# A change to a kernel

A Trainium2 kernel in raw Bass for eight cores. Each change is traced through the code before it is run; then its result is given, and at the end why.

## The inputs

From the reference program:

~~~python
kernel_name = 'mk_flamingo_gated_d4_seqx_r8_8def96'
~~~

The reference program's inputs, by name, type and shape, before any split over the cores:

~~~text
x: float32 [64, 64, 128]
ctx_768: float32 [64, 64, 96]
mask_BxS2_bk0: bool [64, 64]
g_xattn: float32 [4]
g_ffn: float32 [4]
L0_xattn_q_w: float32 [128, 128]
L0_xattn_q_b: float32 [128]
L0_xattn_k_w: float32 [96, 128]
L0_xattn_k_b: float32 [128]
L0_xattn_v_w: float32 [96, 128]
L0_xattn_v_b: float32 [128]
L0_xattn_ln_g: float32 [128]
L0_xattn_ln_b: float32 [128]
L0_xattn_tln_g: float32 [96]
L0_xattn_tln_b: float32 [96]
L0_ffn_gate_weight: float32 [32, 128]
L0_ffn_e_score_correction_bias: float32 [32]
L0_ffn_experts_gate_up: float32 [32, 128, 128]
L0_ffn_experts_down: float32 [32, 128, 64]
L0_ffn_shared_gate_w: float32 [128, 128]
L0_ffn_shared_up_w: float32 [128, 128]
L0_ffn_shared_down_w: float32 [128, 128]
L1_xattn_Wq: float32 [128, 128]
L1_xattn_bq: float32 [128]
L1_xattn_Wk: float32 [96, 128]
L1_xattn_bk: float32 [128]
L1_xattn_Wv: float32 [96, 128]
L1_xattn_bv: float32 [128]
L1_xattn_Wo: float32 [128, 128]
L1_xattn_bo: float32 [128]
L1_ffn_router_w: float32 [8, 128]
L1_ffn_experts_bias: float32 [8]
L1_ffn_w1: float32 [8, 128, 256]
L1_ffn_w3: float32 [8, 128, 256]
L1_ffn_w2: float32 [8, 256, 128]
L1_ffn_sw1: float32 [1, 128, 256]
L1_ffn_sw3: float32 [1, 128, 256]
L1_ffn_sw2: float32 [1, 256, 128]
L2_xattn_Wq: float32 [128, 512]
L2_xattn_Wk: float32 [96, 512]
L2_xattn_Wv: float32 [96, 512]
L2_xattn_Wo: float32 [512, 128]
L2_xattn_bo: float32 [128]
L2_ffn_gate_w: float32 [8, 128]
L2_ffn_w1: float32 [8, 128, 128]
L2_ffn_w2: float32 [8, 128, 128]
L2_ffn_w3: float32 [8, 128, 128]
L2_ffn_w1s: float32 [1, 128, 128]
L2_ffn_w2s: float32 [1, 128, 128]
L2_ffn_w3s: float32 [1, 128, 128]
L3_xattn_ln_x_g: float32 [96]
L3_xattn_ln_x_b: float32 [96]
L3_xattn_ln_l_g: float32 [128]
L3_xattn_ln_l_b: float32 [128]
L3_xattn_qn_g: float32 [64]
L3_xattn_kn_g: float32 [64]
L3_xattn_Wq: float32 [128, 128]
L3_xattn_Wkv: float32 [256, 96]
L3_xattn_Wlkv: float32 [256, 128]
L3_xattn_Wo: float32 [128, 128]
L3_xattn_bo: float32 [128]
L3_ffn_router_w: float32 [4, 128]
L3_ffn_rn_g: float32 [128]
L3_ffn_rn_b: float32 [128]
L3_ffn_w1: float32 [4, 128, 256]
L3_ffn_ln_g: float32 [4, 256]
L3_ffn_ln_b: float32 [4, 256]
L3_ffn_w2: float32 [4, 256, 128]
L3_ffn_on_g: float32 [128]
L3_ffn_on_b: float32 [128]
~~~

## The kernel

This version passes the check below. Parts that the changes do not touch are left out, as marked.

~~~python
import concourse.bass as bass
from concourse import mybir
from contextlib import ExitStack
F32 = mybir.dt.float32
F32R = mybir.dt.float32r
U8 = mybir.dt.uint8
I32 = mybir.dt.int32
ALU = mybir.AluOpType
ACT = mybir.ActivationFunctionType
AX = mybir.AxisListType
CORES = 8
P = 128
SEQS, SEQ, D, DC = 64 // CORES, 64, 128, 96
TILES = SEQS * SEQ // P
COLS = TILES * P
EPS = 1e-5
A0, F0, A1, F1, A2, F2, A3, F3 = PHASES = range(8)
# ... lines 18 to 25 left out
EXPERTS = {F0: 32, F1: 8, F2: 8, F3: 4}
TOP = {F0: 6, F1: 2, F2: 2, F3: 2}
SHARED = {F0: 1, F1: 2, F2: 1}
CHUNKS = {F0: 17, F1: 18, F2: 9}
AHEAD = {F0: 5, F1: 5, F2: 0}
# ... lines 31 to 35 left out
ROUTER_AT = {F0: slice(0, 32), F1: slice(32, 40), F2: slice(40, 48), F3: slice(48, 52)}
# ... lines 37 to 41 left out
PIECES = {F0: 4, F1: 3, F2: 2}
# ... lines 43 to 71 left out
        K = allocate(nc, ctx, A, out)
# ... lines 73 to 91 left out
ROUTE_STEPS = {F0: 33, F1: 18, F2: 19, F3: 24}
def allocate(nc, ctx, A, out):
    K = Kernel()
    K.A, K.out = A, out
    def sb(name, shape, dt=F32):
        return ctx.enter_context(nc.sbuf_tensor(name, shape, dt))
# ... lines 98 to 104 left out
    K.ln_steps = signal("ln_steps", LN_STEPS)
    K.factors = signal("factors", per(1, *PHASES) | {F3: 2})
    K.y_ready = signal("y_ready", per(1, *PHASES))
    K.yT_psum = signal("yT_psum", per(1, A0, F0, A1, F1, F2, F3))
    K.yT_ready = signal("yT_ready", per(1, A0, F0, A1, F1, F2, F3))
    K.x_done = signal("x_done", per(T, *PHASES))
    K.q_psum = signal("q_psum", per(1, A0, A1))
    K.q_ready = signal("q_ready", per(1, A0, A1))
    K.k_psum = signal("k_psum", per(1, A0, A1))
    K.k_ready = signal("k_ready", per(1, A0, A1))
    K.v_psum = signal("v_psum", per(1, A0, A1))
    K.v_ready = signal("v_ready", per(1, A0, A1))
    K.ctx_psum = signal("ctx_psum", {A2: 8, A3: 2})
    K.ctx_read = signal("ctx_read", {A2: 8, A3: 2})
    K.front_psum = signal("front_psum", {A2: 5, A3: 8})
    K.front_read = signal("front_read", {A2: 5, A3: 8})
    K.kbd_ready = signal("kbd_ready", per(T, A0, A1))
    K.s_psum = signal("s_psum", per(T, *ATTENTION))
    K.max_steps = signal("max_steps", {A0: T, A1: 2 * T, A2: T, A3: 2 * T})
    K.shift_ready = signal("shift_ready", per(T, *ATTENTION))
    K.probs_ready = signal("probs_ready", per(T, *ATTENTION))
    K.pT_psum = signal("pT_psum", per(T, *ATTENTION))
    K.pT_ready = signal("pT_ready", per(T, *ATTENTION))
    K.av_psum = signal("av_psum", per(T, *ATTENTION))
    K.sum_steps = signal("sum_steps", per(T, *ATTENTION))
    K.out_ready = signal("out_ready", per(T, *ATTENTION))
    K.oT_psum = signal("oT_psum", per(T, A1, A2, A3))
    K.oT_ready = signal("oT_ready", per(T, A1, A2, A3))
    K.proj_psum = signal("proj_psum", per(T, A1, A2, A3))
    K.res_steps = signal("res_steps", per(T, *ATTENTION))
    K.squares = signal("squares", {A3: T})
    K.rms_steps = signal("rms_steps", {A3: 2 * T})
    K.rms_ready = signal("rms_ready", {A3: T})
    K.qk_normed = signal("qk_normed", {A3: T})
    K.maskbias = signal("maskbias", {A3: 1})
    K.v_made = signal("v_made", {A3: 2})
    routed = {p: CHUNKS[p] - SHARED[p] for p in CHUNKS}
    K.g_psum = signal("g_psum", CHUNKS | {F3: 2 * T})
    K.u_psum = signal("u_psum", CHUNKS)
    K.c_psum = signal("c_psum", {F0: routed[F0], F1: EXPERTS[F1], F2: routed[F2]})
    K.y_high = signal("y_high", per(1, *CHUNKS))
    K.y_low = signal("y_low", per(1, *CHUNKS))
    K.up_high = signal("up_high", CHUNKS)
    K.up_low = {"pool": signal("up_low_pool", {p: pool_splits(p, up_split_at) for p in CHUNKS}),
                "dve": signal("up_low_dve", {p: CHUNKS[p] - pool_splits(p, up_split_at) for p in CHUNKS})}
    K.down_high = signal("down_high", CHUNKS)
    K.down_low = {"pool": signal("down_low_pool", {p: pool_splits(p, down_split_at) for p in CHUNKS}),
                  "dve": signal("down_low_dve", {p: CHUNKS[p] - pool_splits(p, down_split_at) for p in CHUNKS})}
    K.c_read = signal("c_read", {F2: routed[F2]})
    K.scaled_g = signal("scaled_g", {F2: routed[F2]})
    K.silu_ready = signal("silu_ready", CHUNKS)
    K.prod_made = signal("prod_made", CHUNKS)
    K.hid_made = signal("hid_made", CHUNKS)
    K.hid_high = signal("hid_high", CHUNKS)
    by_vector = {p: sum(hidden_low_by_vector(p, j) for j in range(CHUNKS[p])) for p in CHUNKS}
    K.hid_low = {"pool": signal("hid_low_pool", {p: CHUNKS[p] - by_vector[p] for p in CHUNKS}),
                 "dve": signal("hid_low_dve", by_vector)}
    K.hid_ready = signal("hid_ready", {F3: Q3})
    K.down_done = signal("down_done", CHUNKS | {F3: E3})
    K.dt_ready = signal("dt_ready", per(T, *CHUNKS))
    K.outT_psum = signal("outT_psum", per(T, *CHUNKS))
    K.logits_psum = signal("logits_psum", per(1, *EXPERTS))
    K.logits_ready = signal("logits_ready", {F0: 1})
    K.exp_ready = signal("exp_ready", per(1, F1, F2, F3))
    K.route_steps = signal("route_steps", ROUTE_STEPS)
    K.cw_psum = signal("cw_psum", per(1, *CHUNKS))
    K.cw_steps = signal("cw_steps", per(1, *CHUNKS))
    K.cwT_ready = signal("cwT_ready", per(1, *CHUNKS))
    K.sq_ready = signal("sq_ready", {F3: T})
    K.var_steps = signal("var_steps", {F3: T})
    K.z_ready = signal("z_ready", {F3: T})
    K.zT_psum = signal("zT_psum", {F3: Q3})
    K.mix_steps = signal("mix_steps", {F3: E3})
    K.onorm_steps = signal("onorm_steps", {F3: 2 * T + 2})
    K.scale_steps = signal("scale_steps", {F3: 1})
    K.ctx_loaded = once("ctx_loaded")
    K.ctxT_loaded = once("ctxT_loaded")
    K.x_loaded = once("x_loaded")
    K.params_loaded = once("params_loaded")
    K.first_weights = once("first_weights")
    K.weights_loaded = once("weights_loaded")
    K.mask_loaded = once("mask_loaded")
    K.experts_loaded = {p: once(f"experts_loaded_{p}") for p in EXPERTS}
    K.stored = once("stored")
    K.v_moved = once("v_moved")
    K.ctx_steps = once("ctx_steps")
    K.ctx_factors = once("ctx_factors")
    K.ctxn_ready = once("ctxn_ready")
    K.cT_psum = once("cT_psum")
    K.cT_ready = once("cT_ready")
    K.const_steps = once("const_steps")
    K.gates_ready = once("gates_ready")
    K.fill = once("fill")
    K.sel_ready = once("sel_ready")
    K.w3_steps = once("w3_steps")
    K.rinv_ready = once("rinv_ready")
    K.sel_steps = once("sel_steps")
    K.bias3_psum = once("bias3_psum")
    K.X = sb("X", [P, TILES, D])
    K.mask_words = sb("mask_words", [P, TILES, SEQ // 4], I32)
    K.mask = K.mask_words[:, :, :].bitcast(U8)
    K.ident = sb("ident", [P, P])
    K.cols = sb("cols", [P, N_COLUMNS])
    K.rows = sb("rows", [P, N_ROWS])
    K.router = sb("router", [P, 52])
    K.logit_bias3 = sb("logit_bias3", [P, E3])
    K.w_first = sb("w_first", [P, D])
    K.w_first_c = sb("w_first_c", [DC, 2 * D])
    K.w_x = sb("w_x", [P, 14 * D])
    K.w_c = sb("w_c", [DC, 12 * D])
    K.ctx = sb("ctx", [P, TILES, DC])
    K.ctxn = sb("ctxn", [P, TILES, DC])
    K.cT = {A0: sb("cT_first", [DC, COLS]), A1: sb("ctxT", [DC, COLS]), A3: sb("cT_last", [DC, COLS])}
    K.cT[A2] = K.cT[A1]
    K.yT = sb("yT", [P, COLS])
    K.yt = sb("yt", [P, TILES, D])
    K.stats = sb("stats", [P, TILES, 6])
    K.mv = sb("mv", [P, TILES, 2])
    K.rstd = sb("rstd", [P, 4, TILES])
    K.minus_half = sb("minus_half", [P, 32])
    K.cstats = sb("cstats", [P, TILES, 6])
    K.cmv = sb("cmv", [P, TILES, 2])
    K.crstd = sb("crstd", [P, 2, TILES])
# ... lines 228 to 236 stand in the diff
    at = CHUNKS[F2] * 3 * P
    K.raw = {F0: raw[:, :], F1: raw1[:, :], F2: raw[:, 0:at]}
    K.w1 = raw[:, at:at + E3 * HID3].rearrange("p (e h) -> p e h", e=E3)
    K.w2 = raw[:, at + E3 * HID3:at + 2 * E3 * HID3].rearrange("p (c d) -> p c d", c=Q3)
    K.up_ring = sb("up_ring", [P, RING, 2, 2 * P], F32R)
    K.down_ring = sb("down_ring", [P, RING, 2, P], F32R)
    K.attn = sb("attn", [P, 10820])
    K.work = sb("work", [P, 15 * COLS])
    K.split = sb("split", [P, 6 * COLS], F32R)
    K.ps = ctx.enter_context(nc.psum_tensor("ps", [P, 8, 512], F32))
    K.bank = [K.ps[:, i, :] for i in range(8)]
    K.col = {n: K.cols[:, i:i + 1] for i, n in enumerate(COLUMNS)}
    at = len(COLUMNS)
    K.ln3_g, K.ln3_b = K.cols[:, at:at + Q3], K.cols[:, at + Q3:at + 2 * Q3]
    K.row = {n: K.rows[:, i * D:(i + 1) * D] for i, n in enumerate(ROWS)}
    at = len(ROWS) * D
    K.ebias0, K.ebias1 = K.rows[:, at:at + 32], K.rows[:, at + 32:at + 40]
    K.gates = K.rows[:, at + 40:at + 48]
    K.rcol = {p: K.router[:, at] for p, at in ROUTER_AT.items()}
    x, c = K.w_x[:, :], K.w_c[:, :]
    K.w = {
        A0: {"q": K.w_first[:, :], "k": K.w_first_c[:, 0:D], "v": K.w_first_c[:, D:2 * D]},
        A1: {"q": x[:, 0:D], "o": x[:, D:2 * D], "k": c[:, 0:D], "v": c[:, D:2 * D]},
        A2: {"q": x[:, 2 * D:6 * D], "o": x[:, 6 * D:10 * D].rearrange("p (c n) -> p c n", c=PAIRS2),
             "k": c[:, 2 * D:6 * D], "v": c[:, 6 * D:10 * D]},
        A3: {"qkv": x[:, 10 * D:13 * D], "o": x[:, 13 * D:14 * D], "kv": c[:, 10 * D:12 * D]},
    }
    K.v = {p: carve(K, p) for p in PHASES}
    return K
class Views:
    def __init__(self):
        self.at = {}
    def take(self, place, *shape):
        n = 1
        for x in shape:
            n *= x
        at = self.at.get(id(place), 0)
        self.at[id(place)] = at + n
        v = place[:, at:at + n]
        assert v.shape[1] == n, (at, n)
        names = " ".join("abcde"[:len(shape)])
        if len(shape) > 1:
            v = v.rearrange(f"p ({names}) -> p {names}", **{n: x for n, x in zip("abcde", shape)})
        return v
def carve(K, p):
    V = Views()
    a, w, r = K.attn, K.work, K.split
    T = TILES
    if p in (A0, A1):
        V.qz = V.take(a, 2, T, P)
        V.vd = V.take(a, T, GROUP, 2, 2, DH + 1)
        V.zeroed = (0, V.at[id(a)])
        V.diag = V.take(a, GROUP)
        V.ksel = V.take(a, 2, T, SEQ)
        V.kbd = [V.take(a, 2, GROUP, SEQ) for _ in range(2)]
        V.probs = [V.take(a, HEADS, SEQ) for _ in range(2)]
        V.pT = [V.take(a, GROUP, P) for _ in range(2)]
        V.out = V.take(a, T, D)
        V.outT = V.take(a, COLS)
        V.res = V.take(a, T, D)
        V.max = V.take(a, 2, HEADS)
        V.rsum = V.take(a, HEADS)
    if p == A2:
        V.k = V.take(a, PAIRS2, COLS)
        V.vd = V.take(a, T, 2, PAIRS2, DH2 + 1)
        V.q = V.take(a, PAIRS2, COLS)
        V.out = V.take(a, T, PAIRS2, 2, DH2)
        V.v = V.out.rearrange("p t j h d -> p t (j h d)")
        V.probs = [V.take(a, PAIRS2, 2, SEQ) for _ in range(2)]
        V.pT = [V.take(a, PAIRS2, P) for _ in range(2)]
        V.outT = [V.take(w, PAIRS2, P) for _ in range(2)]
        V.res = V.take(a, T, D)
        V.max = V.take(a, 2, 2, PAIRS2)
        V.rsum = V.take(a, 2, PAIRS2)
    if p == A3:
        V.raw = V.take(a, T, 5, D)
        V.vd = V.take(a, T, 2, 2, DH2 + 1)
        V.sq = V.take(a, T, 3, D)
        V.ss = V.take(a, T, 3, 2)
        V.rms = V.take(a, T, 3, 2)
        V.normed = V.take(a, 3, T, D)
        V.q = V.take(a, COLS)
# ... lines 319 to 323 left out
        V.outT = V.take(w, COLS)
# ... lines 325 to 327 left out
    if p in CHUNKS:
        V.silu = [V.take(w, COLS) for _ in range(2)]
        V.hid = [V.take(w, COLS) for _ in range(2)]
        V.dt = V.take(w, COLS)
        V.prod = [V.take(w, COLS) for _ in range(AHEAD[p] or 3)]
        if p == F2:
            V.scaled = [V.take(w, COLS) for _ in range(2)]
            V.c = [V.take(w, COLS) for _ in range(2)]
        V.hid_hi = [V.take(r, COLS) for _ in range(2)]
        V.hid_lo = [V.take(r, COLS) for _ in range(2)]
        V.y_hi = V.take(r, COLS)
        V.y_lo = V.take(r, COLS)
    if p == F3:
        V.z = V.take(w, T, E3 * HID3)
        V.hid = [V.take(w, COLS) for _ in range(4)]
# ... lines 343 to 355 left out
def sync_program(nc, sp, K):
# ... lines 357 to 379 left out
    load_experts(F1)
# ... lines 381 to 1069 left out
def expert_of(p, r):
    return r // 2 if p == F1 else r
# ... lines 1072 to 1124 left out
def experts_tensor(nc, pe, K, p):
# ... lines 1126 to 1143 left out
    def combine(r):
# ... lines 1145 to 1152 left out
        mm(bank[C_BANKS[r % 2]], K.sel[p][:, r, :], K.cwT[p][:, :], start=True, stop=True).then_inc(K.c_psum.sem, 1)
# ... lines 1154 to 1163 left out
    def context(i):
        if p == F0 and i == 0:
            small_context_tensor(nc, pe, K, A1)
        elif p == F1 and i < 4:
# ... lines 1168 to 1170 left out
    def context_read():
        if p == F0:
            pe.wait_ge(K.v_ready.sem, K.v_ready.value(A1, 1))
        elif p == F1:
# ... lines 1175 to 1207 left out
def experts_scalar(nc, act, K, p):
# ... lines 1209 to 1231 left out
    def context(i):
        if p == F0 and i == 1:
            small_context_scalar(nc, act, K, A1)
        elif p == F1 and i < 4:
# ... lines 1236 to 1272 left out
def experts_pool(nc, pool, K, p):
    V = K.v[p]
    if p == F1:
# ... lines 1276 to 1291 left out
def experts_vector(nc, dve, K, p):
# ... lines 1293 to 1330 left out
    def weights_split():
        E = 32 if p == F0 else 8
        cwT = K.cwT[p]
# ... lines 1334 to 1336 left out
        dve.tensor_copy(cwT[0:E, :], r_bank[0:E, :]).then_inc(K.cw_steps.sem, 1)
        dve.wait_ge(K.cw_steps.sem, K.cw_steps.value(p, 1))
        dve.tensor_tensor(cwT[32:32 + E, :], r_bank[0:E, :], cwT[0:E, :].bitcast(F32), ALU.subtract)\
# ... lines 1340 to 1385 left out
R1_STEPS = {F1: 7, F2: 3, F3: 4}
ROUTE_PARTS = {F0: 8, F1: 3, F2: 1, F3: 1}
ROUTE_AT = {F0: (0, 0, 0, 1, 1, 2, 2, 3), F1: (0, 0, 0)}
def route_views(K, p):
    R = Kernel()
    E = 32 if p == F0 else 8
    R.E, at = E, 0
# ... lines 1393 to 1410 left out
    R.best, R.tmp, R.d, R.e, R.sel, R.cw = (take(TILES, n) for n in (8, E, E, E, E, E))
# ... lines 1412 to 1443 left out
def route_first(nc, dve, K, p, bank):
# ... lines 1445 to 1451 left out
    if p == F1:
# ... lines 1453 to 1474 left out
def route_second(nc, dve, K, p, steps, part):
# ... lines 1476 to 1506 left out
    elif p == F0 and part == 4:
        top_marks(nc, dve, R, steps, R.sel, R.masked, R.best[:, :, k - 1:k], 32)
    elif p == F0 and part == 5:
        top_ranks(nc, dve, R, steps, 32)
    elif p == F0 and part == 6:
        top_pick(nc, dve, R, steps, R.sel, 32, k)
        dve.tensor_tensor(R.d, R.score, R.sel, ALU.mult).then_inc(steps.sem, steps.one())
# ... lines 1514 to 1516 left out
    elif p == F1 and part == 0:
        top_marks(nc, dve, R, steps, R.sel, R.score, R.best[:, :, k - 1:k], 8)
    elif p == F1 and part == 1:
        top_ranks(nc, dve, R, steps, 8)
        top_pick(nc, dve, R, steps, R.sel, 8, k)
    elif p == F1:
        dve.wait_ge(K.exp_ready.sem, K.exp_ready.value(p, 1))
        dve.tensor_tensor(R.tmp, R.e, R.sel, ALU.mult).then_inc(steps.sem, steps.one())
        dve.wait_ge(steps.sem, steps.value())
        over_sum(R.cw, R.tmp, 0.0, 1.0)
    else:
# ... lines 1528 to 1530 left out
        top_marks(nc, dve, R, steps, R.sel, R.masked, R.best[:, :, k - 1:k], 8)
        top_ranks(nc, dve, R, steps, 8)
        top_pick(nc, dve, R, steps, R.sel, 8, k)
        if p == F2:
            dve.tensor_tensor(R.cw, R.masked, R.sel, ALU.mult).then_inc(steps.sem, steps.one())
        else:
            dve.tensor_tensor(R.biased, R.masked, R.sel, ALU.mult).then_inc(steps.sem, steps.one())
# ... lines 1538 to 1621 left out
    dve.tensor_copy(V.rn_b, K.col["rn_b"].to_broadcast([P, P])).then_inc(K.w3_steps, 1)
    dve.tensor_scalar(K.rows[:, 4 * D:6 * D], K.rows[:, 4 * D:6 * D], K.gates[:, 7:8], None, ALU.mult)\
        .then_inc(K.w3_steps, 1)
def l3_experts_vector(nc, dve, K):
    p = F3
    V = K.v[p]
    def variance(t):
        dve.wait_ge(K.sq_ready.sem, K.sq_ready.value(p, t + 1))
        if t >= 2:
            dve.wait_ge(K.rinv_ready, t - 1)
        dve.tensor_scalar(V.var[:, t % 2, :], V.ss[:, t % 2, :], 1.0 / HID3, EPS, ALU.mult, ALU.add)\
            .then_inc(K.var_steps.sem, 1)
    def normed(t):
        dve.wait_ge(K.rinv_ready, t + 1)
        for e in range(E3):
            last = dve.tensor_scalar(V.z[:, t, e * HID3:(e + 1) * HID3], hidden3(K, t, e),
                                     V.rinv[:, t % 2, e:e + 1], None, ALU.mult)
        last.then_inc(K.z_ready.sem, 1)
    def mix(e):
        dve.wait_ge(K.down_done.sem, K.down_done.value(p, e + 1))
        if e:
            dve.wait_ge(K.mix_steps.sem, K.mix_steps.value(p, e))
        for t in range(TILES):
            out, c = K.bank[D3_BANKS[e % 2]][:, t * D:(t + 1) * D], V.cw[:, t, e:e + 1]
            if e == 0:
                last = dve.tensor_scalar(V.mixed[:, t, :], out, c, None, ALU.mult)
            else:
                last = dve.scalar_tensor_tensor(out=V.mixed[:, t, :], in0=out, scalar=c, in1=V.mixed[:, t, :],
                                                op0=ALU.mult, op1=ALU.add)
        last.then_inc(K.mix_steps.sem, 1)
    dve.wait_ge(K.bias3_psum, 1)
    dve.tensor_copy(K.logit_bias3[:, :], K.bank[R3_BANK][:, 0:E3]).then_inc(K.w3_steps, 1)
    dve.tensor_scalar(K.rcol[F3], K.rcol[F3], K.col["rn_g"], None, ALU.mult).then_inc(K.w3_steps, 1)
    dve.wait_ge(K.w3_steps, W3_PREPARED + 2)
    variance(0)
    for t in range(TILES):
        if t + 1 < TILES:
            variance(t + 1)
        normed(t)
        if t == 1:
            steps = route_first(nc, dve, K, p, K.bank[R3_BANK])
    route_second(nc, dve, K, p, steps, 0)
    dve.wait_ge(steps.sem, steps.value())
    dve.wait_ge(K.y_ready.sem, K.y_ready.value(p, 1))
    dve.tensor_tensor(K.X[:, :, :], K.X[:, :, :], K.row["on_b"].unsqueeze(1).to_broadcast([P, TILES, D]), ALU.add)\
        .then_inc(K.scale_steps.sem, 1)
    for e in range(E3):
        mix(e)
    dve.wait_ge(K.mix_steps.sem, K.mix_steps.value(p, E3))
    osteps = Steps(K.onorm_steps, p)
    row_stats(nc, dve, lambda t: V.mixed[:, t, :], K.cstats, K.cmv, K.crstd, osteps)
    for t in range(TILES):
        last = dve.scalar_tensor_tensor(out=V.onorm[:, t, :], in0=V.mixed[:, t, :], scalar=K.cmv[:, t, 0:1],
                                        in1=K.row["on_g"], op0=ALU.subtract, op1=ALU.mult)
    last.then_inc(osteps.sem, osteps.one())
    osteps.ended()
    dve.wait_ge(osteps.sem, osteps.value())
    dve.wait_ge(K.scale_steps.sem, K.scale_steps.value(p, 1))
    dve.wait_ge(K.ctx_factors, 2)
    for t in range(TILES):
        dve.scalar_tensor_tensor(out=K.X[:, t, :], in0=V.onorm[:, t, :], scalar=K.crstd[:, 1, t:t + 1], in1=K.X[:, t, :],
                                 op0=ALU.mult, op1=ALU.add).then_inc(K.x_done.sem, 1)
SMALL_FILLS = 6
A2_FILLS, A3_FILLS = SMALL_FILLS + 1, SMALL_FILLS + 2
def small_fill(nc, pool, K):
    V = K.v[A0]
    lo, hi = V.zeroed
    pool.memset(K.attn[:, lo:hi], 0.0).then_inc(K.fill, 1)
    pool.memset(V.diag, 1.0).then_inc(K.fill, 1)
    pool.wait_ge(K.fill, 2)
    for hh in range(2):
        pool.memset(V.vd[half(hh), :, :, :, hh, DH].rearrange("p t j y -> p (t j) y"), 1.0)
    for y in range(2):
        dg = V.diag[half(y)]
        pool.affine_select(out=dg, in_=dg, compare_op=ALU.is_ge, fill=0.0, base=0,
                           pattern=[[-DH, GROUP]], channel_multiplier=1).then_inc(K.fill, 1)
    pool.wait_ge(K.fill, 4)
    for y in range(2):
        dg = V.diag[half(y)]
        pool.affine_select(out=dg, in_=dg, compare_op=ALU.is_ge, fill=0.0, base=DH - 1,
# ... lines 1702 to 1711 stand in the diff
    pool.memset(K.score3[:, :, :], -MASKED).then_inc(K.sel_steps, 1)
    pool.wait_ge(K.sel_steps, 2)
    for ones in R.resets.values():
        last = pool.memset(ones[:, :, 0:1], 0.0)
    last.then_inc(K.sel_steps, 1)
    pool.wait_ge(K.sel_steps, 3)
    for lo in (0, 32):
        v = raws[F0][lo:lo + 32].rearrange("p a (m i) -> p a m i", m=2)
        pool.affine_select(out=v, in_=v, compare_op=ALU.not_equal, fill=1.0, base=0,
                           pattern=[[-2, 16], [-1, 2], [0, SEQ]], channel_multiplier=1).then_inc(K.sel_steps, 1)
        v = raws[F1][lo:lo + 32]
        pool.affine_select(out=v, in_=v, compare_op=ALU.not_equal, fill=1.0, base=0,
                           pattern=[[-1, 8], [0, P]], channel_multiplier=1).then_inc(K.sel_steps, 1)
    pool.wait_ge(K.sel_steps, 7)
    for p in (F0, F1):
        pool.tensor_copy(K.sel[p][:, :, :], raws[p]).then_inc(K.sel_ready, 1)
def pool_program(nc, pool, K):
    pool.memset(K.minus_half[:, :], -0.5).then_inc(K.const_steps, 1)
    pool.memset(K.ident[:, :], 0.0).then_inc(K.const_steps, 1)
    pool.wait_ge(K.const_steps, 2)
    pool.affine_select(out=K.ident[:, :], in_=K.ident[:, :], compare_op=ALU.not_equal, fill=1.0, base=0,
                       pattern=[[-1, P]], channel_multiplier=1).then_inc(K.const_steps, 1)
    power_pool(nc, pool, K, K.ctx_steps, 2 * TILES + 1, K.crstd[:, 1, :], K.crstd[:, 0, :], K.ctx_factors)
    for p in PHASES:
        x_factors_pool(nc, pool, K, p)
        if p == A0:
            small_fill(nc, pool, K)
            keys_spread(nc, pool, K, A0, 0)
            keys_spread(nc, pool, K, A0, 1)
        if p in (A0, A1, A2):
            splits_first_pool(nc, pool, K, p + 1)
        if p in (A0, A1):
            for t in range(2, TILES):
                keys_spread(nc, pool, K, p, t)
        if p == A0:
            selectors(nc, pool, K)
        if p == A3:
            V = K.v[A3]
            for t in range(TILES):
                power_pool(nc, pool, K, K.rms_steps.sem, K.rms_steps.value(p, 2 * t + 2),
                           V.rms[:, t, :, :].rearrange("p c h -> p (c h)"), V.ss[:, t, :, :].rearrange("p c h -> p (c h)"),
                           K.rms_ready.sem)
        if p == F3:
            V = K.v[F3]
            for t in range(TILES):
                power_pool(nc, pool, K, K.var_steps.sem, K.var_steps.value(p, t + 1), V.rinv[:, t % 2, :],
                           V.var[:, t % 2, :], K.rinv_ready)
            power_pool(nc, pool, K, K.onorm_steps.sem, K.onorm_steps.value(p, 2 * TILES + 1), K.crstd[:, 1, :],
                       K.crstd[:, 0, :], K.ctx_factors)
        if p in CHUNKS:
            experts_pool(nc, pool, K, p)
def scalar_program(nc, act, K):
    act.wait_ge(K.params_loaded, 32)
    act.activation(K.gates, K.gates, ACT.Tanh).then_inc(K.gates_ready, 1)
    small_context_scalar(nc, act, K, A0)
    for p in PHASES:
        if p in (A1, A2):
            act.wait_ge(K.x_done.sem, K.x_done.start[p])
            splits_first_scalar(nc, act, K, p + 1)
        if p in (A0, A1):
            small_scalar(nc, act, K, p)
        elif p == A2:
            l2_scalar(nc, act, K)
        elif p == A3:
            l3_scalar(nc, act, K)
        elif p == F3:
            l3_experts_scalar(nc, act, K)
        else:
            experts_scalar(nc, act, K, p)
def vector_program(nc, dve, K):
    dve.wait_ge(K.ctx_loaded, 16)
    csteps = Once(K.ctx_steps)
    rows_normed(nc, dve, K.ctxn, lambda t: K.ctx[:, t, :], K.cstats, K.cmv, K.crstd, csteps, (K.ctx_factors, 1), K.ctxn_ready)
    for p in PHASES:
        x_normed(nc, dve, K, p)
        if p == A0:
            dve.wait_ge(K.gates_ready, 1)
        if p in (A0, A1):
            small_vector(nc, dve, K, p)
        elif p == A2:
# ... lines 1792 to 1814 left out
def kernel(**inputs):
# ... lines 1816 to 1818 left out
    I = {n: np.asarray(a) for n, a in inputs.items()}
# ... lines 1820 to 1860 left out
    for c in range(CORES):
        own = slice(c * SEQS, (c + 1) * SEQS)
        ctx = I["ctx_768"][own].reshape(TILES, P, DC)
        maps.append(shared | {
            "x": I["x"][own].reshape(TILES, P, D).transpose(1, 0, 2), "ctx": ctx.transpose(1, 0, 2),
            "ctxT": ctx.reshape(COLS, DC).T,
# ... lines 1867 to 1876 left out
~~~

## The check

Each version is built for the chip and then run in the instruction-level simulator with its race detector on. The run must end, and the outputs must be finite and agree with the reference within bounds. A version can fail by a data race, a semaphore race, a deadlock, NaN or inf, wrong values, a read of memory that it has not written, or a refusal by the build. The simulator fills memory that was never written with NaN and refuses most reads of bytes that still belong to an earlier tile.

## Change 1, to the kernel above

~~~diff
--- before.py
+++ after.py
@@ -228,9 +228,9 @@
     K.route = sb("route", [P, 2048])
     K.score3 = sb("score3", [P, TILES, 8])
     K.rn_b, K.wmean = sb("rn_b", [P, P]), sb("wmean", [P, E3])
-    K.sel = {F0: sb("sel_pairs", [64, 16, P], F32R), F1: sb("sel_ones", [64, 8, P], F32R)}
+    K.sel = {F0: sb("sel_pairs", [P, 16, P], F32R), F1: sb("sel_ones", [P, 8, P], F32R)}
     K.sel[F2] = K.sel[F1]
-    K.cwT = {F0: sb("cwT_32", [64, COLS], F32R), F1: sb("cwT_8", [64, COLS], F32R)}
+    K.cwT = {F0: sb("cwT_32", [P, COLS], F32R), F1: sb("cwT_8", [P, COLS], F32R)}
     K.cwT[F2] = K.cwT[F1]
     raw = sb("raw", [P, CHUNKS[F0] * 3 * P])
     raw1 = sb("raw1", [P, CHUNKS[F1] * 3 * P])
@@ -1702,10 +1702,11 @@
                            pattern=[[DH, GROUP]], channel_multiplier=-1).then_inc(K.fill, 1)
     pool.wait_ge(K.fill, SMALL_FILLS)
 def selectors(nc, pool, K):
-    raws = {F0: K.work[0:64, 0:16 * P].rearrange("p (a n) -> p a n", a=16),
-            F1: K.work[0:64, 16 * P:24 * P].rearrange("p (a n) -> p a n", a=8)}
-    pool.memset(K.work[0:64, 0:24 * P], 0.0).then_inc(K.sel_steps, 1)
+    raws = {F0: K.work[:, 0:16 * P].rearrange("p (a n) -> p a n", a=16),
+            F1: K.work[:, 16 * P:24 * P].rearrange("p (a n) -> p a n", a=8)}
+    pool.memset(K.work[:, 0:24 * P], 0.0).then_inc(K.sel_steps, 1)
     pool.memset(K.cwT[F1][:, :].bitcast(F32), 0.0)
+    pool.memset(K.cwT[F0][:, :].bitcast(F32), 0.0)
     R = route_views(K, F0)
     for ones in R.resets.values():
         pool.memset(ones, 1.0)
~~~

### Trace

1. The hunks.
 - Hunk 1a: `K.sel` F0 goes from [64, 16, P] to [P, 16, P], and F1 from [64, 8, P] to [P, 8, P]. F2 aliases F1.
 - Hunk 1b: `K.cwT` F0 and F1 go from [64, COLS] to [P, COLS]. F2 aliases F1.
 - Hunk 2a: `raws` become views over all partitions of `K.work`, columns 0:2048 and 2048:3072.
 - Hunk 2b: the `K.work` memset covers 128 partitions and still gives one `sel_steps` increment.
 - Hunk 2c: a new Pool memset zeroes `K.cwT[F0]`, with no increment, beside the existing one for `K.cwT[F1]`.

2. Space. Per partition, `sel_pairs` is 16 x 128 x 4 = 8192 bytes, `sel_ones` 4096, and each `cwT` 512 x 4 = 2048. Only dim 0 changes. The allocator reserves a tile's bytes on every partition even when it has fewer than 128 rows, so growth is zero bytes.

3. Bounds in `K.work`. TILES = 8 x 64 / 128 = 4 and COLS = 512, so `K.work` has 15 x 512 = 7680 columns, and 24 x 128 = 3072 fits. Both rearranges match: 2048 = 16 x 128 and 1024 = 8 x 128.

4. Are all 128 rows of `K.sel` written before a read? `pool.memset(K.work[:, 0:24 * P], 0.0)` zeroes every row. The affine_selects for `lo` = 0 and 32 write ones into rows 0:64 only, so rows 64:128 stay zero. `pool.tensor_copy(K.sel[p][:, :, :], raws[p])` then moves [128, 16, 128] and [128, 8, 128] with equal shapes on both sides. Every row is written, and the upper half is zero.

5. The semaphore count: the work memset makes 1, score3 makes 2, the last reset makes 3, and two trips of two affine_selects make 7. The waits are 2, 3 and 7. The new memset adds nothing, so the count holds. The copies wait for 7, which includes the wide memset's completion.

6. Are all 128 rows of `K.cwT` written before the matmul reads them? `combine` multiplies `K.sel[p][:, r, :]` by `K.cwT[p][:, :]`, now contracting 128 partitions.
 - F0: DVE writes 0:32 and 32:64, and the new memset supplies 64:128.
 - F1 and F2: E = 8, so DVE writes 0:8 and 32:40. The existing memset, whose `[:, :]` now spans 128 rows, supplies the rest.
 No row is left as NaN. Rows 64:128 multiply zero by zero, so the sum is unchanged, for r = 0, a middle r and the last alike.

7. Can the new F0 memset land after, or unordered with, DVE's `dve.tensor_copy(cwT[0:E, :], ...)`? Formerly Pool never wrote `cwT[F0]`, so this is a new write-after-write pair. The memset carries no increment, but it precedes the `R.resets` memsets on Pool, whose last raises `sel_steps` to 3. The Trainium skill states that the GpSimd queue is strict FIFO per core, and that an instruction completes only when all eight cores are done. A later Pool completion therefore implies that the earlier memset has landed.

8. Does DVE acquire that order before `weights_split`? `R.resets` belongs to `route_views(K, F0)` and is written by Pool for the F0 routing, which runs on DVE in `route_second` (`top_ranks` at part 5). Its consumer must already be ordered behind those memsets for the passing version to be race-free. The exact wait is in left-out lines. The weights come from that routing, so `weights_split` follows it. PE's reads also need Pool's `sel_ready`, incremented after all of this.

9. Does widening the `K.work` memset collide with another user of rows 64:128? A0 and A1 views take only `K.attn`. The printed users of `w` are A2's and A3's `outT` and the expert views, all starting at column 0 or following in sequence. Those full-partition users already overlap the old rows 0:64 of columns 0:3072, so whatever orders them against Pool also orders the new rows. A user confined to rows 64:128 does not appear in the printed lines.

10. Legality. The new memset is Pool on SBUF through `.bitcast(F32)`, the same form as the F1 line. Matmul operands start at partition 0 with K = 128, which the array holds. The output stays [128, 512] in one bank, with unchanged start and stop flags. Pool's copies read and write matching partitions, so each core reads only its own 16, and a wait stands in front in any case.

11. Deadlock: no wait or increment is added or removed. Pool only spends more time in A0.

12. Weighing. No fault was found. The riskiest new access is the uncounted memset of `K.cwT[F0]` against DVE's later write. It is closed by Pool order up to `last.then_inc(K.sel_steps, 1)`, with the DVE-side wait unseen. The forecast is a pass with unchanged values.

Verdict before the run: it passes the check (chance of passing: 91 in 100).

### Result

The version passed the check. It also gave the right result on a Trainium2 chip.

## Why change 1 passed

A near version failed with a data race:

~~~text
RaceCondition: Serialization hazard (Pool instruction with Q7 core 4 writing SBUF partitions 64-79 then Pool instruction with Q7 core 0 writing SBUF partitions 64-79): the earlier instruction is Pool instruction #36 and engine Pool is only synchronized with Pool instructions through #22 when the current instruction issues; two Q7 cores both reading, or both writing, the same 16 SBUF partitions at the same time can corrupt data and hang the Pool engine (seen on trn2 hardware). Make the Pool engine wait for the earlier instruction's completion before it issues the current one.
Earlier instruction:
I-156 :  PL Memset out=[dt.float32@cwT_8_set:[[512, 128], [1, 512]]] mode=Const constant=0 
[cut]
~~~

From that version to this one:

~~~diff
--- before.py
+++ after.py
@@ -1707,5 +1707,5 @@
     pool.memset(K.work[:, 0:24 * P], 0.0).then_inc(K.sel_steps, 1)
     pool.memset(K.cwT[F1][:, :].bitcast(F32), 0.0)
-    pool.memset(K.cwT[F0][64:P, :].bitcast(F32), 0.0)
+    pool.memset(K.cwT[F0][:, :].bitcast(F32), 0.0)
     R = route_views(K, F0)
     for ones in R.resets.values():
~~~

The place most easily broken is the added Pool memset. It directly follows `pool.memset(K.cwT[F1][:, :].bitcast(F32), 0.0)`, with no wait between.

The rule comes from the message and from how Pool compute counts cores: from the operand's start partition. `pool.memset(K.cwT[F0][:, :].bitcast(F32), 0.0)` starts at partition 0, as its neighbour does. Partitions 64-79 therefore fall to core 4 in both, and each core takes its own instructions in order.

In the near version the operand was `K.cwT[F0][64:P, :]`, so core 0 served 64-79. Core 4 could still be writing them for `cwT_8_set`, the memset I-156 of the message: "Q7 core 4 writing SBUF partitions 64-79 then ... Q7 core 0". The later instruction is cut off, but core 0 on 64-79 means an operand that starts at partition 64; the versions differ in the `64:P` memset only, and with that memset started at 0 the report is gone, so it is that memset. The Trainium skill's GPSIMD page adds that consecutive Pool instructions are no barrier between cores.

The start-32 affine_selects stand behind `pool.wait_ge(K.sel_steps, 3)`, so the wide memsets are complete there. Values hold because rows 64:128 of both matmul operands are zero.

The trace in hindsight. Steps 4 and 6 decided the values: all 128 rows are written before the matmul, and the upper half is zero. Recounted, 2048, 3072, 7680 columns and the seven `sel_steps` increments are right. 

The gap is which Q7 core serves the new memset's partitions beside the F1 memset. Step 10 touches core ownership only for the copies, and step 7 looks only at DVE. Starting both memsets at 0 is what mattered, and the trace never names it.

Step 8 rests on left-out lines for the DVE wait, and step 9 on unseen users of `K.work`. The pass settles both for the simulator; the result on the chip was also right.

To carry over. When a Pool compute instruction is added beside another with no wait between, compare start partitions: if they differ and the ranges that both read, or both write, overlap, different Q7 cores may touch the same 16 partitions, so a completion wait, an explicit drain or, as here, the same start partition is needed.
